# A change to a kernel

A Trainium2 kernel in raw Bass. Each change is traced through the code before it is run; then its result is given, and at the end why.

## The inputs

From the reference program:

~~~python
kernel_name = 'mk_flamingo_gated_d2_seqx_r4_598e35'
~~~

The reference program's inputs, by name, type and shape:

~~~text
x: float32 [8, 112, 256]
ctx_1024: float32 [8, 375, 256]
g_xattn: float32 [2]
g_ffn: float32 [2]
L0_ffn_w1: float32 [1024, 256]
L0_ffn_conv_w: float32 [1024, 1, 3]
L0_ffn_conv_b: float32 [1024]
L0_ffn_w2: float32 [256, 1024]
L1_xattn_Wq: float32 [256, 256]
L1_xattn_bq: float32 [256]
L1_xattn_Wk: float32 [256, 256]
L1_xattn_bk: float32 [256]
L1_xattn_Wv: float32 [256, 256]
L1_xattn_bv: float32 [256]
L1_xattn_Wo: float32 [256, 256]
L1_xattn_bo: float32 [256]
L1_ffn_input_patterns: float32 [2048, 256]
L1_ffn_process_input_weights: float32 [1024, 2048]
L1_ffn_process_values: float32 [1024, 128]
L1_ffn_output_input_weights: float32 [2048, 128]
L1_ffn_output_patterns: float32 [2048, 256]
~~~

## The kernel

This version passes the check below. Parts that the changes do not touch are left out, as marked.

~~~python
import numpy as np
import concourse.bass as bass
from concourse import mybir
from contextlib import ExitStack
F32, BF16, I32 = mybir.dt.float32, mybir.dt.bfloat16, mybir.dt.int32
ALU = mybir.AluOpType
ACT = mybir.ActivationFunctionType
AX = mybir.AxisListType
B, S, D, SC = 8, 112, 256, 375
DH = D // 128
KB, RB = 16, 24
CT = 4
T = S + KB - 1
# ... lines 14 to 26 stand in the diff
class PsumPlan:
    def __init__(self, nbanks):
# ... lines 29 to 32 left out
    def add(self, name, *banks):
        before = []
        for b in banks:
            if self.last[b] is not None and self.last[b] not in before:
                before.append(self.last[b])
        self.uses[banks[0]] += 1
        if (name if isinstance(name, str) else name[0]) not in SIGNALLED_BY_RESULT:
            self.drains[banks[0]] += 1
        g = Group(name, banks, self.uses[banks[0]], self.drains[banks[0]], before)
        for b in banks:
            self.last[b] = g
        self.groups[name] = g
    def __getitem__(self, name):
        return self.groups[name]
def plan_psum():
# ... lines 48 to 53 left out
        for half in range(2):
# ... lines 55 to 68 left out
    for b in range(B):
        for c in range(KCH):
            ring(("V", b, c))
# ... lines 72 to 78 stand in the diff
        ring(("pathT", m))
    for b in range(B):
# ... lines 81 to 85 left out
    for half in range(2):
        ring(("sxbc", half))
    for c in range(HT):
        for half in range(2):
            ring(("ffn_up", c, half))
    for half in range(2):
        ring(("hmaxT", half))
    for half in range(2):
        ring(("s2bc", half))
    for b in range(B):
        ring(("ffn_down", b))
# ... lines 97 to 119 stand in the diff
            ring(("lnT3", h, half))
    for m in range(NIT // 2):
        ring(("patT", m))
    for i in range(NIT):
        for half in range(2):
# ... lines 125 to 148 left out
    for b in range(B):
        p.add(("spread", b), b % 4)
# ... lines 151 to 157 stand in the diff
        class Region:
            def __init__(self, start):
                self.at = start
            def take(self, name, shape, dt=F32):
                size = int(np.prod(shape[1:])) * (2 if dt == BF16 else 4)
                h = nc.alloc_sbuf_tensor_at(name, list(shape), dt, offset=self.at)
                self.at += (size + 31) // 32 * 32
                return h
        top = (nc.sbuf_base + 63) // 64 * 64
        ra = Region(top)
        ident = ra.take("ident", [128, 128])
        identb = ra.take("identb", [128, 128], BF16)
# ... lines 170 to 176 stand in the diff
        iota_i = ra.take("iota_i", [128, 1], I32)
# ... lines 178 to 186 stand in the diff
        seed = ra.take("seed", [128, 48], BF16)
        eps = ra.take("eps", [128, 1])
        x = ra.take("x", [S, B, D])
        gates = ra.take("gates", [128, 4])
        tg = ra.take("tg", [128, 4])
        bn6 = ra.take("bn6", [S, B, 6])
        mv = ra.take("mv", [S, B, 2])
        sd = ra.take("sd", [S, B])
        rstd = ra.take("rstd", [S, B])
# ... lines 196 to 204 stand in the diff
        cb = ra.take("cb", [128, HT])
# ... lines 206 to 213 left out
        actscr = ra.take("actscr", [128, D])
# ... lines 215 to 227 stand in the diff
        w1n = rn.take("w1n", [128, 2048])
# ... lines 229 to 231 left out
        ln0T = rn.take("ln0T", [128, DH, TOK])
# ... lines 233 to 239 stand in the diff
        LG = rz.take("LG", [128, T, 50], BF16)
# ... lines 241 to 246 left out
        dist = Region(rd.at).take("dist", [S, B, KB, RB])
# ... lines 248 to 250 left out
        rd.at = max(rd.at, rx.at + 4 * B * KB * RB)
# ... lines 252 to 268 left out
        q2 = rf.take("q2", [128, HT, TOK], BF16)
        rt = Region(c0)
        re_ = Region(rt.at)
# ... lines 272 to 286 stand in the diff
        ln3T = r1.take("ln3T", [128, DH, TOK])
# ... lines 288 to 322 left out
        assert r1.at <= loads.at, (r1.at - c0, loads.at - c0)
        patn = loads.take("patn", [128, NIT, D])
        oiwn = loads.take("oiwn", [128, NOT, DPV])
# ... lines 326 to 334 stand in the diff
        drained = [sem(f"drained{i}") for i in range(8)]
        def fill(ins, name):
            ins.then_inc(filled[plan[name].banks[0]], 1)
        def drain(ins, name):
            ins.then_inc(drained[plan[name].banks[0]], 1)
        def wait_filled(eng, name):
            g = plan[name]
            eng.wait_ge(filled[g.banks[0]], g.nth)
        def wait_drained(eng, name):
            kind = name if isinstance(name, str) else name[0]
            if kind == "expand":
# ... lines 346 to 351 stand in the diff
                eng.wait_ge(gel_ready, 2 * name[1] + name[2] + 1)
            elif kind == "output":
                eng.wait_ge(acts_ready, 3)
            else:
                g = plan[name]
                eng.wait_ge(drained[g.banks[0]], g.nth_drain)
        def claim(eng, name):
            for g in plan[name].before:
                wait_drained(eng, g.name)
        def bank(name):
            return ps[plan[name].banks[0]]
        def bankb(name):
# ... lines 364 to 379 stand in the diff
                n[0] += 1
                ins.then_inc(s, 1)
                return n[0]
            def settle(upto=None):
                eng.wait_ge(s, n[0] if upto is None else upto)
            return did, settle
        def wait_values(eng, step):
            if step % 4 == 3:
                wait_filled(eng, ("pv", step // 4))
            else:
                eng.wait_ge(pv_part, 3 * (step // 4) + step % 4 + 1)
# ... lines 391 to 397 left out
        def _(sp):
# ... lines 399 to 416 left out
            sp.dma_start(cw[:, :, :], conv_w.rearrange("(c p) o k -> p c (o k)", p=128)).then_inc(loaded["small"], 16)
            sp.dma_start(cb[:, :], conv_b.rearrange("(c p) -> p c", p=128),
                         allow_slow_non_contiguous=True).then_inc(loaded["small"], 16)
            sp.dma_start(bvr[0:1, :], bv_in.rearrange("(o d) -> o d", o=1)).then_inc(loaded["small"], 16)
            sp.dma_start(bor[0:1, :], bo_in.rearrange("(o d) -> o d", o=1)).then_inc(loaded["small"], 16)
# ... lines 422 to 440 stand in the diff
                    wait_filled(sp, ("piwT", i - 2, NIT // 4 - 1))
                sp.dma_start(piw[:, i % 2, :], piw_in[128 * i:128 * (i + 1), :]).then_inc(loaded[f"piw{i % 2}"], 16)
            for b in range(B):
                sp.wait_ge(x_ready, 3 * B + b + 1)
                sp.dma_start(out[b], x[:, b, :]).then_inc(stored, 16)
            sp.wait_ge(stored, 16 * B)
# ... lines 447 to 455 stand in the diff
                    did(pool.memset(steps[:, r, m:m + 1], float((m + 1) * 4 ** (7 - r))))
            did(pool.memset(eps[:, :], 1e-5))
            did(pool.iota(iota_i[:, :], [[0, 1]], base=0, channel_multiplier=1))
# ... lines 459 to 461 left out
            for t in (ident, identb):
                did(pool.affine_select(out=t[:, :], in_=t[:, :], compare_op=ALU.not_equal, fill=1.0, base=0,
                                       pattern=[[-1, 128]], channel_multiplier=1))
# ... lines 465 to 472 stand in the diff
                                       pattern=[[-n, g], [0, j]], channel_multiplier=1))
                settle()
                did(pool.affine_select(out=v, in_=v, compare_op=ALU.is_ge, fill=0.0, base=n - 1,
                                       pattern=[[n, g], [0, j]], channel_multiplier=-1))
            settle()
            for a, u in zip(same, under):
# ... lines 479 to 488 stand in the diff
                settle()
# ... lines 490 to 507 stand in the diff
            tt, ts, stt = dve.tensor_tensor, dve.tensor_scalar, dve.scalar_tensor_tensor
            def layernorm(n, src, dst):
                for b in range(B):
                    if n:
                        dve.wait_ge(x_ready, (n - 1) * B + b + 1)
# ... lines 513 to 522 left out
                for b in range(B):
                    ts(dst[:, b, :], src[:, b, :], mv[:, b, 0:1], rstd[:, b:b + 1],
                       ALU.subtract, ALU.mult).then_inc(ln_ready, 1)
            dve.wait_ge(loaded["x"], 16)
# ... lines 527 to 545 stand in the diff
                    wait_filled(dve, nm)
                    drain(dve.tensor_copy(
                        ctxT[:, h, b, :].rearrange("p (k r) -> p k r", r=RB),
                        bank(nm)[:, :].rearrange("p (k r) -> p k r", r=32)[:, :, 0:RB]), nm)
            dve.wait_ge(bb_ready, 1)
# ... lines 551 to 586 left out
            at = [0, None]
# ... lines 588 to 724 left out
            for c in range(HT):
                did(tt(hs[:, c, :], hs[:, c, :], s2bc[:, :], ALU.mult))
                if c:
                    ts(q2[:, c - 1, :], hs[:, c - 1, :], MAGIC, MAGIC, ALU.add, ALU.subtract).then_inc(q2_ready, 1)
                settle()
            ts(q2[:, HT - 1, :], hs[:, HT - 1, :], MAGIC, MAGIC, ALU.add, ALU.subtract).then_inc(q2_ready, 1)
            for b in range(B):
                nm = ("ffn_down", b)
# ... lines 733 to 780 stand in the diff
                for half in range(2):
# ... lines 782 to 787 left out
            def largest(k, lanes, keep):
# ... lines 789 to 811 left out
                for r in range(16):
# ... lines 813 to 837 left out
                    step = float(4 ** (7 - r % 8))
# ... lines 839 to 903 left out
        def _(act):
            did, settle = counter(act, scl)
            fn = act.activation
# ... lines 907 to 938 left out
            for m in range(KB // 2):
                nm = ("skew", m)
                wait_filled(act, nm)
                drain(fn(skewed[:, :, 2 * m:2 * m + 2, :].rearrange("p b k r -> p k b r"),
                         bank(nm)[0:T, 0:2 * B * RB].rearrange("p (k b r) -> p k b r", k=2, b=B), ACT.Sqrt), nm)
# ... lines 944 to 955 stand in the diff
            act.wait_ge(loaded["small"], 96)
            fn(tg[:, :], gates[:, :], ACT.Tanh).then_inc(tg_ready, 1)
            act.wait_ge(ones_v_ready, 1)
# ... lines 959 to 964 left out
            for w in range(2):
                for h in range(2):
                    nm = ("ternT", w, h)
                    wait_filled(act, nm)
                    if w == 0:
# ... lines 970 to 981 stand in the diff
                wait_filled(act, nm)
                drain(fn(path[:, b, :, :].rearrange("p c s -> p (c s)"), bank(nm)[:, 0:4 * S], ACT.Copy), nm)
# ... lines 984 to 988 left out
            for c in range(HT + 1):
                if c < HT:
# ... lines 991 to 994 left out
                    fn(ct0[:, c % 2, :].rearrange("p (b s) -> p b s", b=B), hb[:, c % 2, :, 1:S + 1], ACT.Identity,
                       bias=cb[:, c:c + 1], scale=cws[:, c, 1:2]).then_inc(ct0_ready, 1)
                if c >= 1:
                    act.wait_ge(conv_done, c)
                    fn(hs[:, c - 1, :], ct0[:, (c - 1) % 2, :], ACT.Silu).then_inc(silu_done, 1)
            root(2)
            for h in range(DH):
                for half in range(2):
# ... lines 1003 to 1032 stand in the diff
                    nm = ("lnT3", h, half)
                    wait_filled(act, nm)
                    drain(fn(ln3T[:, h, 448 * half:448 * half + 448], bank(nm)[:, 0:448], ACT.Copy), nm)
# ... lines 1036 to 1070 left out
        def _(pe):
            mm, tr = pe.matmul, pe.transpose
# ... lines 1073 to 1156 left out
            for w in range(2):
                pe.wait_ge(tern_ready, w + 1)
                for h in range(2):
                    nm = ("ternT", w, h)
                    claim(pe, nm)
                    for i in range(8):
                        if w == 0:
                            src = tern[0][:, D * i + 128 * h:D * i + 128 * h + 128]
                        else:
# ... lines 1166 to 1172 stand in the diff
                    for h in range(DH):
                        ins = mm(bank(nm)[:, 0:SC], wkP[:, h, 128 * t:128 * t + 128], ctxT[:, h, b, 0:SC],
# ... lines 1175 to 1251 left out
            ln_transposes(2, "lnT2", ln2, ident)
# ... lines 1253 to 1337 stand in the diff
                nm = ("patT", m)
# ... lines 1339 to 1383 left out
            def sel_transpose(k):
# ... lines 1385 to 1388 left out
                src = sel if k == 1 else picked
# ... lines 1390 to 1476 left out
def kernel(**inputs):
# ... lines 1478 to 1480 left out
    arrays, args = {}, []
    for name in INPUTS:
        a = np.ascontiguousarray(inputs[name])
# ... lines 1484 to 1488 stand in the diff
~~~

## The check

Each version is built for the chip and then run in the instruction-level simulator with its race detector on. The run must end, and the outputs must be finite and agree with the reference within bounds. A version can fail by a data race, a semaphore race, a deadlock, NaN or inf, wrong values, a read of memory that it has not written, or a refusal by the build. The simulator fills memory that was never written with NaN and refuses most reads of bytes that still belong to an earlier tile.

## Change 1, to the kernel above

~~~diff
--- before.py
+++ after.py
@@ -14,13 +14,17 @@
 HID, HT = 1024, 8
 NH, HD = 16, 16
 KC, KCH = 125, 3
+K_PARTS = (0, 1, 0, 1, 0, 2)
+Q_PARTS = (0, 0, 1, 1, 2, 0)
+SR = HD * len(K_PARTS)
+LAG = 5
 VW = NH * (HD + 1) + 15
 NI, NP, NO, DPV = 2048, 1024, 2048, 128
 NIT, NPT, NOT = NI // 128, NP // 128, NO // 128
 BIG = 1.0e30
 MAGIC = 12582912.0
 TOK = B * S
-SIGNALLED_BY_RESULT = ("expand", "ffn_down", "pattern", "output", "spread")
+SIGNALLED_BY_RESULT = ("expand", "ffn_down", "wo", "pattern", "output", "spread")
 class Group:
     def __init__(self, name, banks, nth, nth_drain, before):
         self.name, self.banks, self.nth, self.nth_drain, self.before = name, banks, nth, nth_drain, before
@@ -72,7 +76,7 @@
     for w in range(2):
         for h in range(2):
             ring(("ternT", w, h))
-    for t in range(4):
+    for t in range(2):
         for b in range(B):
             ring(("kT", t, b))
     for m in range(3):
@@ -97,23 +101,24 @@
     for h in range(DH):
         for half in range(2):
             ring(("lnT2", h, half))
-    for t in range(4):
-        for half in range(2):
+    for half in range(2):
+        for t in range(2):
             ring(("qT", t, half))
-    for b in range(-1, B + 1):
-        for t in range(4):
-            if b + 1 < B:
-                for u in range(2):
-                    p.add(("smax", b + 1, t, u), 2 * u, 2 * u + 1)
-            if 0 <= b < B:
-                for c in range(KCH):
-                    p.add(("scoreT", b, t, c), 4 + (KCH * t + c) % 2)
-            if 0 <= b < B and t == 1:
-                p.add(("pv", b), 6)
-            if b >= 1 and t >= 1:
-                p.add((("pvT", "oT", "wo")[t - 1], b - 1), 7)
-        if b + 1 < B:
-            p.add(("negmT", b + 1), 7)
+    for f in range(-LAG - 1, 4 * B + 4):
+        if 0 <= f + LAG + 1 < 4 * B:
+            p.add(("qstack", f + LAG + 1), 3)
+        if 0 <= f + LAG < 4 * B:
+            for i in range(4):
+                p.add(("smax", f + LAG, i), (4 * (f + LAG) + i) % 3)
+        if 0 <= f < 4 * B:
+            for c in range(KCH):
+                p.add(("scoreT", f, c), 4 + (KCH * f + c) % 2)
+            if f % 4 == 1:
+                p.add(("pv", f // 4), 6)
+        if f >= 4 and f % 4 >= 1:
+            p.add((("pvT", "oT", "wo")[f % 4 - 1], f // 4 - 1), 7)
+        if 0 <= f + 1 < 4 * B:
+            p.add(("negT", f + 1), 3)
     n[0] = 0
     for h in range(DH):
         for half in range(2):
@@ -151,7 +156,7 @@
     return p
 def build_program(nc, x_in, ctx_in, g_xattn, g_ffn, w1_in, conv_w, conv_b, w2_in,
                   wq_in, bq_in, wk_in, bk_in, wv_in, bv_in, wo_in, bo_in,
-                  pat_in, piw_in, pval_in, oiw_in, opat_in, out):
+                  pat_in, piw_in, pval_in, oiw_in, opat_in, out, key_parts):
     plan = plan_psum()
     ctx = ExitStack()
     with ctx:
@@ -170,7 +175,7 @@
         ones = ra.take("ones", [128, 128])
         same = [ra.take(f"same{n}", [B * n, B * n], BF16) for n in (NIT, NPT)]
         under = [ra.take(f"under{n}", [B * n, B * n], BF16) for n in (NIT, NPT)]
-        gmask = ra.take("gmask", [128, 4])
+        pick = ra.take("pick", [128, 3, 8, SR], BF16)
         skewI = ra.take("skewI", [128, T + KB - 1])
         skewB = ra.take("skewB", [128, T + KB - 1], BF16)
         steps = ra.take("steps", [128, 8, 3])
@@ -178,9 +183,6 @@
         iota_t = ra.take("iota_t", [128, T])
         blk_i = ra.take("blk_i", [128, 1], I32)
         blk = ra.take("blk", [128, 1])
-        lane_i = ra.take("lane_i", [128, 1], I32)
-        lane = ra.take("lane", [128, 1])
-        onerow = ra.take("onerow", [128, 1])
         first_up = ra.take("first_up", [128, 1])
         last_big = ra.take("last_big", [128, 1])
         wavepad = ra.take("wavepad", [128, T])
@@ -196,9 +198,9 @@
         bb = ra.take("bb", [S, B])
         aa = ra.take("aa", [128, CT * B])
         aaT = ra.take("aaT", [CT * B, 128])
-        bqP = ra.take("bqP", [128, 4])
-        bkP = ra.take("bkP", [128, 4])
-        bqs = ra.take("bqs", [128, 4])
+        bqP = ra.take("bqP", [128, 2])
+        bkP = ra.take("bkP", [128, 2])
+        bqs = ra.take("bqs", [128, 2])
         bvr = ra.take("bvr", [1, D])
         bor = ra.take("bor", [1, D])
         cw = ra.take("cw", [128, HT, 3])
@@ -215,13 +217,15 @@
         rw = Region(ra.at)
         w1T = rw.take("w1T", [128, DH, HID], BF16)
         w2T = rw.take("w2T", [128, HT, D], BF16)
-        wqP = rw.take("wqP", [128, DH, 512])
-        wkP = rw.take("wkP", [128, DH, 512])
+        wqP = rw.take("wqP", [128, DH, D])
+        wkP = rw.take("wkP", [128, DH, D])
         wvT = rw.take("wvT", [128, DH, D])
         woT = rw.take("woT", [128, DH, D])
         piw = Region(ra.at).take("piw", [128, 2, NI])
         rk = Region(rw.at)
-        kT = rk.take("kT", [128, 4, B, SC])
+        ks = rk.take("ks", [128, 3, NH, SC], BF16)
+        kx = rk.take("kx", [128, 2, SC])
+        kp = rk.take("kp", [128, 2, 3, SC], BF16)
         v1 = rk.take("v1", [KC, KCH, B, VW])
         rn = Region(rw.at)
         wnat = rn.take("wnat", [128, 4, 2, D])
@@ -233,7 +237,7 @@
         rl = Region(rw.at)
         piwT = rl.take("piwT", [128, NIT, NP])
         ln3 = rl.take("ln3", [S, B, D])
-        c0 = rk.at
+        c0 = max(rk.at, rl.at)
         rc = Region(c0)
         ctxP = rc.take("ctxP", [128, CT, B, D])
         rz = Region(c0)
@@ -272,15 +276,16 @@
         ln2 = rt.take("ln2", [S, B, D])
         ln2T = rt.take("ln2T", [128, DH, TOK])
         E = re_.take("E", [KC, 6, 4 * S])
-        negm = re_.take("negm", [S, 2, 512])
         rt.at = max(rt.at, re_.at)
-        qT = rt.take("qT", [128, 4, TOK])
-        qm = rt.take("qm", [128, 2, 4, 4, S])
+        qx32 = rt.take("qx32", [128, 2, TOK])
+        qp = rt.take("qp", [128, 2, 3, TOK], BF16)
+        qs = rt.take("qs", [128, 3, NH, S], BF16)
+        negm = rt.take("negm", [S, NH])
+        negp = rt.take("negp", [S, 2, NH, 3], BF16)
         pvs = rt.take("pvs", [128, 4 * S])
         rs = rt.take("rs", [S, NH])
         o = rt.take("o", [S, NH, HD])
         oT = rt.take("oT", [128, DH, S])
-        gated = rt.take("gated", [S, D])
         loads = Region(max(rd.at, rf.at) - 4 * (NIT * D + NOT * DPV + NOT * D + NPT * DPV))
         assert rt.at <= loads.at
         r1 = Region(c0)
@@ -326,9 +331,7 @@
         opat = loads.take("opat", [128, NOT, D])
         pval = loads.take("pval", [128, NPT, DPV])
         assert max(rd.at, rf.at, loads.at) <= nc.sbuf_usable_end, (rd.at, rf.at, nc.sbuf_usable_end)
-        psmax = [ctx.enter_context(nc.psum_tensor(f"psmax{i}", [128, 2, 512], F32)) for i in range(2)]
-        ps = [psmax[i // 2][:, i % 2, :] for i in range(4)]
-        ps += [ctx.enter_context(nc.psum_tensor(f"ps{i}", [128, 512], F32))[:, :] for i in range(4, 8)]
+        ps = [ctx.enter_context(nc.psum_tensor(f"ps{i}", [128, 512], F32))[:, :] for i in range(8)]
         def sem(name):
             return ctx.enter_context(nc.semaphore(name))
         filled = [sem(f"filled{i}") for i in range(8)]
@@ -346,6 +349,8 @@
                 eng.wait_ge(x_ready, name[1] + 1)
             elif kind == "ffn_down":
                 eng.wait_ge(x_ready, B + name[1] + 1)
+            elif kind == "wo":
+                eng.wait_ge(x_ready, 2 * B + name[1] + 1)
             elif kind == "spread":
                 eng.wait_ge(x_ready, 3 * B + name[1] + 1)
             elif kind == "pattern":
@@ -364,16 +369,18 @@
             return ps[plan[name].banks[0]][:, :].bitcast(BF16)
         names = ("x", "ctx0", "ctx1", "ctx2", "ctx3", "again", "attnW", "ffnW", "small", "biasP", "pat", "oiw", "opat", "pval", "piw0", "piw1")
         loaded = {n: sem(f"loaded_{n}") for n in names}
-        (consts_ready, onerow_ready, pads_ready, stored, tg_ready, var_ready, sd_ready, ln_ready, bb_ready, aa_ready,
+        (consts_ready, stored, tg_ready, var_ready, sd_ready, ln_ready, bb_ready, aa_ready,
          wabs_ready, winv_ready, tern_ready, ones_v_ready, path_zero, seed_ready, path_done, x_ready, qx_ready, sx_ready, hb_ready,
-         ct0_ready, conv_done, silu_done, hmax_ready, s2_ready, q2_ready, hmax_part, negm_ready, qm_ready, praw_ready,
+         ct0_ready, conv_done, silu_done, hmax_ready, s2_ready, q2_ready, hmax_part, neg_ready, q_split, k_split, k_ones,
          pv_part, o_ready, cnt_ready, tie_ready, sel_ready, gel_ready, gel_used, acts_ready, pmx_ready, pmd_ready,
          psh_ready, pexp_ready, esel_ready, agg_ready, vec, scl, pol) = [sem(n) for n in (
-             "consts_ready onerow_ready pads_ready stored tg_ready var_ready sd_ready ln_ready bb_ready aa_ready "
+             "consts_ready stored tg_ready var_ready sd_ready ln_ready bb_ready aa_ready "
              "wabs_ready winv_ready tern_ready ones_v_ready path_zero seed_ready path_done x_ready qx_ready sx_ready hb_ready "
-             "ct0_ready conv_done silu_done hmax_ready s2_ready q2_ready hmax_part negm_ready qm_ready praw_ready "
+             "ct0_ready conv_done silu_done hmax_ready s2_ready q2_ready hmax_part neg_ready q_split k_split k_ones "
              "pv_part o_ready cnt_ready tie_ready sel_ready gel_ready gel_used acts_ready pmx_ready pmd_ready "
              "psh_ready pexp_ready esel_ready agg_ready vec scl pol").split()]
+        parts_stored = [sem(f"parts_stored{i}") for i in range(2)]
+        stack_loaded = [sem(f"stack_loaded{i}") for i in range(3)]
         def counter(eng, s):
             n = [0]
             def did(ins):
@@ -422,19 +429,39 @@
             for i, g in enumerate((g_xattn, g_ffn)):
                 sp.dma_start(gates[:, 2 * i:2 * i + 2],
                              g.rearrange("(o d) -> o d", o=1).broadcast_to([128, 2])).then_inc(loaded["small"], 16)
-            sp.wait_ge(pads_ready, 1)
             for dst, src in ((bqP, bq_in), (bkP, bk_in)):
-                for g in range(4):
-                    sp.dma_start(dst[32 * g:32 * g + HD, :],
-                                 src.rearrange("(t g d) -> g d t", t=4, g=4)[g],
-                                 allow_slow_non_contiguous=True).then_inc(loaded["biasP"], 16)
-            wait_filled(sp, ("kT", 3, B - 1))
+                sp.dma_start(dst[:, :], src.rearrange("(t p) -> p t", p=128),
+                             allow_slow_non_contiguous=True).then_inc(loaded["biasP"], 16)
+            for u in range(2 * B):
+                t, b = u // B, u % B
+                sp.wait_ge(k_split, u + 1)
+                sp.dma_start(key_parts[b, :, 128 * t:128 * t + 128, :].rearrange("c p s -> p c s"),
+                             kp[:, u % 2, :, :]).then_inc(parts_stored[u % 2], 16)
+            wait_filled(sp, ("kT", 1, B - 1))
             load_context(ctx2, [loaded["again"]] * CT)
+            def load_stack(b):
+                for j, part in enumerate(K_PARTS):
+                    sp.dma_start(ks[HD * j:HD * j + HD, b % 3, :, :],
+                                 key_parts[b, part].rearrange("(n d) s -> d n s", d=HD)
+                                 ).then_inc(stack_loaded[b % 3], 16)
+            for i in range(2):
+                sp.wait_ge(parts_stored[i], 16 * B)
+            for b in range(3):
+                load_stack(b)
             sp.wait_ge(x_ready, 2 * B)
+            wait_filled(sp, ("scoreT", 3, KCH - 1))
+            load_stack(3)
             sp.dma_start(patn[:, :, :], pat_in.rearrange("(c p) d -> p c d", p=128)).then_inc(loaded["pat"], 16)
+            wait_filled(sp, ("scoreT", 7, KCH - 1))
+            load_stack(4)
             sp.dma_start(oiwn[:, :, :], oiw_in.rearrange("(c p) d -> p c d", p=128)).then_inc(loaded["oiw"], 16)
+            wait_filled(sp, ("scoreT", 11, KCH - 1))
+            load_stack(5)
             sp.dma_start(opat[:, :, :], opat_in.rearrange("(c p) d -> p c d", p=128)).then_inc(loaded["opat"], 16)
             sp.dma_start(pval[:, :, :], pval_in.rearrange("(c p) d -> p c d", p=128)).then_inc(loaded["pval"], 16)
+            for b in range(6, B):
+                wait_filled(sp, ("scoreT", 4 * b - 9, KCH - 1))
+                load_stack(b)
             sp.wait_ge(x_ready, 3 * B)
             for i in range(NPT):
                 if i >= 2:
@@ -447,9 +474,9 @@
         @block.gpsimd
         def _(pool):
             did, settle = counter(pool, pol)
-            for t in (ident, identb, skewI, skewB, bqP, bkP):
+            for t in (ident, identb, skewI, skewB, pick):
                 did(pool.memset(t[:, :], 0.0))
-            for t in (ones, same[0], same[1], gmask):
+            for t in (ones, same[0], same[1]):
                 did(pool.memset(t[:, :], 1.0))
             for r in range(8):
                 for m in range(3):
@@ -465,8 +492,8 @@
             for t in (skewI, skewB):
                 did(pool.affine_select(out=t[:, :], in_=t[:, :], compare_op=ALU.not_equal, fill=1.0, base=KB - 1,
                                        pattern=[[-1, T + KB - 1]], channel_multiplier=1))
-            for t, n in list(zip(same, (NIT, NPT))) + [(gmask, 32)]:
-                j = 1 if t is gmask else n
+            for t, n in zip(same, (NIT, NPT)):
+                j = n
                 v = t[:, :].rearrange("p (g j) -> p g j", j=j)
                 g = v.shape[1]
                 did(pool.affine_select(out=v, in_=v, compare_op=ALU.is_ge, fill=0.0, base=0,
@@ -479,10 +506,15 @@
                 did(pool.affine_select(out=u[:, :], in_=a[:, :], compare_op=ALU.is_gt, fill=0.0, base=0,
                                        pattern=[[1, a.shape[1]]], channel_multiplier=-1))
             settle()
-            pool.memset(wqP[:, :, :], 0.0).then_inc(consts_ready, 1)
-            pool.memset(wkP[:, :, :], 0.0).then_inc(consts_ready, 1)
-            pool.wait_ge(onerow_ready, 1)
-            pool.tensor_scalar(bkP[:, :], bkP[:, :], onerow[:, 0:1], None, ALU.add).then_inc(pads_ready, 1)
+            for j, part in enumerate(Q_PARTS):
+                ins = pool.tensor_copy(pick[:, part, :, HD * j:HD * j + HD],
+                                       identb[:, :].rearrange("p (e d) -> p e d", d=HD))
+                if j < len(Q_PARTS) - 1:
+                    did(ins)
+            ins.then_inc(consts_ready, 1)
+            wait_drained(pool, ("attnWT", 3))
+            wait_filled(pool, ("dist", B - 1))
+            pool.memset(v1[:, :, :, :], 1.0).then_inc(ones_v_ready, 1)
             pool.wait_ge(winv_ready, 1)
             for i, w in enumerate((w1n, w2n)):
                 did(pool.tensor_scalar(w[:, :], w[:, :], winv[:, i:i + 1], MAGIC, ALU.mult, ALU.add))
@@ -490,18 +522,19 @@
                 did(pool.tensor_scalar(w[:, :], w[:, :], -MAGIC, 1.0, ALU.add, ALU.mult))
                 settle()
                 pool.tensor_scalar(tern[i][:, :], w[:, :], 1.0, -1.0, ALU.min, ALU.max).then_inc(tern_ready, 1)
-            wait_drained(pool, ("attnWT", 3))
-            wait_filled(pool, ("dist", B - 1))
-            pool.memset(v1[:, :, :, :], 1.0).then_inc(ones_v_ready, 1)
-            for t in range(4):
-                for half in range(2):
-                    wait_drained(pool, ("qT", t, half))
-            for b in range(B):
-                if b >= 2:
-                    wait_filled(pool, ("scoreT", b - 2, 3, KCH - 1))
-                for g in range(4):
-                    pool.tensor_scalar(qm[:, b % 2, :, g, :], qT[:, :, S * b:S * b + S], gmask[:, g:g + 1], 1.0,
-                                       ALU.mult, ALU.mult).then_inc(qm_ready, 1)
+            for u in range(2 * B):
+                wait_drained(pool, ("kT", u // B, u % B))
+                x32, part = kx[:, u % 2, :], kp[:, u % 2, :, :]
+                did(pool.tensor_tensor(x32, x32, part[:, 0, :], ALU.subtract))
+                settle()
+                if u >= 2:
+                    pool.wait_ge(parts_stored[u % 2], 16 * (u // 2))
+                did(pool.tensor_copy(part[:, 1, :], x32))
+                settle()
+                pool.tensor_tensor(part[:, 2, :], x32, part[:, 1, :], ALU.subtract).then_inc(k_split, 1)
+            pool.wait_ge(k_split, 2 * B)
+            wait_filled(pool, ("ternT", 1, 1))
+            pool.memset(ks[SR:SR + 3, :, :, :], 1.0).then_inc(k_ones, 1)
         @block.vector
         def _(dve):
             did, settle = counter(dve, vec)
@@ -527,19 +560,16 @@
             layernorm(0, x, ln0)
             dve.wait_ge(consts_ready, 1)
             did(dve.tensor_single_scalar(blk_i[:, :], iota_i[:, :], 15, ALU.bitwise_and))
-            did(dve.tensor_single_scalar(lane_i[:, :], iota_i[:, :], 31, ALU.bitwise_and))
             settle()
             did(dve.tensor_copy(blk[:, :], blk_i[:, :]))
-            did(dve.tensor_copy(lane[:, :], lane_i[:, :]))
-            settle()
-            ts(onerow[:, :], lane[:, :], float(HD), None, ALU.is_equal).then_inc(onerow_ready, 1)
+            settle()
             did(ts(first_up[:, :], blk[:, :], 0.5, BIG, ALU.is_gt, ALU.mult))
             did(ts(last_big[:, :], blk[:, :], float(KB - 1), BIG, ALU.is_equal, ALU.mult))
             did(ts(wavepad[:, :], iota_t[:, :], blk[:, 0:1], BIG, ALU.is_lt, ALU.mult))
             did(dve.memset(seed[:, :], 0.0))
             settle()
-            qs = RB - 1 - (SC - 1) % RB
-            did(ts(seed[:, 2 * qs:2 * qs + 1], blk[:, :], float(KB - 1), None, ALU.is_equal))
+            q0 = RB - 1 - (SC - 1) % RB
+            did(ts(seed[:, 2 * q0:2 * q0 + 1], blk[:, :], float(KB - 1), None, ALU.is_equal))
             for b in range(B):
                 for h in range(DH):
                     nm = ("ctxT", b, h)
@@ -733,48 +763,56 @@
                 wait_filled(dve, nm)
                 stt(x[:, b, :], bank(nm)[0:S, 0:D], sx[:, b:b + 1], x[:, b, :], ALU.mult, ALU.add).then_inc(x_ready, 1)
             layernorm(2, x, ln2)
-            for t in range(4):
-                for half in range(2):
-                    wait_filled(dve, ("qT", t, half))
-            did(dve.memset(negm[:, :, :], 0.0))
-            settle()
-            for b in range(-1, B + 1):
-                for t in range(4):
-                    if b + 1 < B:
-                        if b + 1 >= 2 and t == 0:
-                            wait_filled(dve, ("negmT", b - 1))
-                        for u in range(2):
-                            nm = ("smax", b + 1, t, u)
-                            wait_filled(dve, nm)
-                            c0_ = 128 * t + 64 * u + HD
-                            drain(dve.tensor_reduce(negm[:, (b + 1) % 2, c0_:c0_ + 33:32],
-                                                    psmax[u][0:S, :, 0:SC], AX.X, ALU.max, negate=True), nm)
-                    if b >= 1 and t == 1:
-                        nm = ("pvT", b - 1)
+            for half in range(2):
+                for t in range(2):
+                    wait_drained(dve, ("qT", t, half))
+                    cols = slice(448 * half, 448 * half + 448)
+                    did(tt(qx32[:, t, cols], qx32[:, t, cols], qp[:, t, 0, cols], ALU.subtract))
+                    settle()
+                    did(dve.tensor_copy(qp[:, t, 1, cols], qx32[:, t, cols]))
+                    settle()
+                    tt(qp[:, t, 2, cols], qx32[:, t, cols], qp[:, t, 1, cols], ALU.subtract).then_inc(q_split, 1)
+            for f in range(-LAG, 4 * B + 4):
+                b, t = f // 4 - 1, f % 4
+                u = f + LAG
+                if u < 4 * B:
+                    for i in range(4):
+                        nm = ("smax", u, i)
                         wait_filled(dve, nm)
-                        pvt = bank(nm)[0:S, :].rearrange("p (h e) -> p h e", e=32)
-                        did(dve.reciprocal(rs[:, :], pvt[:, :, HD]))
+                        n = 4 * (u % 4) + i
+                        drain(dve.tensor_reduce(negm[:, n:n + 1], bank(nm)[0:S, 0:SC], AX.X, ALU.max, negate=True), nm)
+                    if u % 4 == 3:
+                        for i in range(3):
+                            wait_drained(dve, ("smax", u, i + 1))
+                        part = negp[:, u // 4 % 2, :, :]
+                        did(dve.tensor_copy(part[:, :, 0], negm[:, :]))
                         settle()
-                        drain(tt(o[:, :, :], pvt[:, :, 0:HD], rs[:, :].unsqueeze(2).broadcast_to([S, NH, HD]),
-                                 ALU.mult), nm)
-                    if b >= 1 and t == 3:
-                        nm = ("wo", b - 1)
-                        wait_filled(dve, nm)
-                        drain(stt(x[:, b - 1, :], bank(nm)[0:S, 0:D], tg[0:S, 1:2], x[:, b - 1, :],
-                                  ALU.mult, ALU.add), nm)
-                        wait_drained(dve, nm)
-                        dve.nop().then_inc(x_ready, 1)
-                if b + 1 < B:
-                    nm = ("negmT", b + 1)
+                        did(tt(negm[:, :], negm[:, :], part[:, :, 0], ALU.subtract))
+                        settle()
+                        did(dve.tensor_copy(part[:, :, 1], negm[:, :]))
+                        settle()
+                        did(tt(negm[:, :], negm[:, :], part[:, :, 1], ALU.subtract))
+                        settle()
+                        dve.tensor_copy(part[:, :, 2], negm[:, :]).then_inc(neg_ready, 1)
+                        dve.wait_ge(neg_ready, u // 4 + 1)
+                if b >= 0 and t == 1:
+                    nm = ("pvT", b)
                     wait_filled(dve, nm)
-                    for g in range(4):
-                        q = qm[:, (b + 1) % 2, :, g, :]
-                        ins = stt(q, bank(nm)[:, 0:4 * S].rearrange("p (t s) -> p t s", t=4), gmask[:, g:g + 1], q,
-                                  ALU.mult, ALU.add)
-                        if g == 3:
-                            drain(ins, nm)
-                        else:
-                            did(ins)
+                    pvt = bank(nm)[0:S, :].rearrange("p (h e) -> p h e", e=32)
+                    did(dve.reciprocal(rs[:, :], pvt[:, :, HD]))
+                    settle()
+                    drain(tt(o[:, :, :], pvt[:, :, 0:HD], rs[:, :].unsqueeze(2).broadcast_to([S, NH, HD]),
+                             ALU.mult), nm)
+                if 0 <= f + 1 < 4 * B:
+                    nm = ("negT", f + 1)
+                    wait_filled(dve, nm)
+                    n = 4 * ((f + 1) % 4)
+                    drain(dve.tensor_copy(qs[SR:SR + 3, (f + 1) // 4 % 3, n:n + 4, :].rearrange("p n s -> p (n s)"),
+                                          bank(nm)[SR:SR + 3, 0:4 * S]), nm)
+                if b >= 0 and t == 3:
+                    nm = ("wo", b)
+                    wait_filled(dve, nm)
+                    stt(x[:, b, :], bank(nm)[0:S, 0:D], tg[0:S, 1:2], x[:, b, :], ALU.mult, ALU.add).then_inc(x_ready, 1)
             layernorm(3, x, ln3)
             a0 = cells(acts[0], NIT)
             for i in range(NIT):
@@ -944,12 +982,7 @@
             for i, dst in enumerate((wqP, wkP, wvT, woT)):
                 nm = ("attnWT", i)
                 wait_filled(act, nm)
-                if i < 2:
-                    act.wait_ge(consts_ready, 2)
-                    drain(fn(dst[:, :, :].rearrange("p h (g e) -> p h g e", e=32)[:, :, :, 0:HD],
-                             bank(nm)[:, :].rearrange("p (h g e) -> p h g e", h=DH, e=HD), ACT.Copy), nm)
-                else:
-                    drain(fn(dst[:, :, :].rearrange("p h d -> p (h d)"), bank(nm)[:, :], ACT.Copy), nm)
+                drain(fn(dst[:, :, :].rearrange("p h d -> p (h d)"), bank(nm)[:, :], ACT.Copy), nm)
             act.wait_ge(loaded["ffnW"], 32)
             did(fn(tern[0][:, :], w1n[:, :], ACT.Abs, accum_out=wabs[:, 0:1]))
             fn(tern[1][:, :], w2n[:, :], ACT.Abs, accum_out=wabs[:, 1:2]).then_inc(wabs_ready, 1)
@@ -970,12 +1003,16 @@
                         drain(fn(w1T[:, h, :], bankb(nm), ACT.Copy), nm)
                     else:
                         drain(fn(w2T[:, 4 * h:4 * h + 4, :].rearrange("p c d -> p (c d)"), bankb(nm), ACT.Copy), nm)
-            act.wait_ge(loaded["biasP"], 128)
-            for t in range(4):
-                for b in range(B):
-                    nm = ("kT", t, b)
-                    wait_filled(act, nm)
-                    drain(fn(kT[:, t, b, :], bank(nm)[:, 0:SC], ACT.Identity, bias=bkP[:, t:t + 1]), nm)
+            act.wait_ge(loaded["biasP"], 32)
+            for u in range(2 * B):
+                nm = ("kT", u // B, u % B)
+                t = u // B
+                wait_filled(act, nm)
+                if u >= 2:
+                    act.wait_ge(k_split, u - 1)
+                    act.wait_ge(parts_stored[u % 2], 16 * (u // 2))
+                did(fn(kx[:, u % 2, :], bank(nm)[:, 0:SC], ACT.Identity, bias=bkP[:, t:t + 1]))
+                drain(fn(kp[:, u % 2, 0, :], bank(nm)[:, 0:SC], ACT.Identity, bias=bkP[:, t:t + 1]), nm)
             fn(bqs[:, :], bqP[:, :], ACT.Copy, scale=HD ** -0.5).then_inc(scl, 1)
             for b in range(B):
                 nm = ("path", b)
@@ -1003,30 +1040,38 @@
                     nm = ("lnT2", h, half)
                     wait_filled(act, nm)
                     drain(fn(ln2T[:, h, 448 * half:448 * half + 448], bank(nm)[:, 0:448], ACT.Copy), nm)
-            for t in range(4):
-                for half in range(2):
+            for half in range(2):
+                for t in range(2):
                     nm = ("qT", t, half)
                     wait_filled(act, nm)
-                    drain(fn(qT[:, t, 448 * half:448 * half + 448], bank(nm)[:, 0:448], ACT.Identity,
-                             bias=bqs[:, t:t + 1], scale=HD ** -0.5), nm)
-            for b in range(B + 1):
-                for t in range(4):
-                    if b < B:
-                        step = 4 * b + t
-                        if step >= 2:
-                            wait_values(act, step - 2)
-                        for c in range(KCH):
-                            nm = ("scoreT", b, t, c)
-                            wait_filled(act, nm)
-                            drain(fn(E[:, (KCH * step + c) % 6, :], bank(nm)[0:KC, 0:4 * S], ACT.Exp), nm)
-                    if b >= 1 and t == 0:
-                        nm = ("pv", b - 1)
+                    cols = slice(448 * half, 448 * half + 448)
+                    did(fn(qx32[:, t, cols], bank(nm)[:, 0:448], ACT.Identity, bias=bqs[:, t:t + 1], scale=HD ** -0.5))
+                    drain(fn(qp[:, t, 0, cols], bank(nm)[:, 0:448], ACT.Identity, bias=bqs[:, t:t + 1],
+                             scale=HD ** -0.5), nm)
+            for f in range(-LAG - 1, 4 * B + 4):
+                b, t = f // 4 - 1, f % 4
+                u = f + LAG + 1
+                if u < 4 * B:
+                    nm = ("qstack", u)
+                    wait_filled(act, nm)
+                    n = 4 * (u % 4)
+                    drain(fn(qs[0:SR, u // 4 % 3, n:n + 4, :].rearrange("p n s -> p (n s)"), bank(nm)[0:SR, 0:4 * S],
+                             ACT.Copy), nm)
+                if 0 <= f < 4 * B:
+                    if f >= 2:
+                        wait_values(act, f - 2)
+                    for c in range(KCH):
+                        nm = ("scoreT", f, c)
                         wait_filled(act, nm)
-                        drain(fn(pvs[:, :], bank(nm)[:, 0:4 * S], ACT.Copy), nm)
-                    if b >= 1 and t == 2:
-                        nm = ("oT", b - 1)
-                        wait_filled(act, nm)
-                        drain(fn(oT[:, :, :].rearrange("p h s -> p (h s)"), bank(nm)[:, 0:DH * S], ACT.Copy), nm)
+                        drain(fn(E[:, (KCH * f + c) % 6, :], bank(nm)[0:KC, 0:4 * S], ACT.Exp), nm)
+                if b >= 0 and t == 0:
+                    nm = ("pv", b)
+                    wait_filled(act, nm)
+                    drain(fn(pvs[:, :], bank(nm)[:, 0:4 * S], ACT.Copy), nm)
+                if b >= 0 and t == 2:
+                    nm = ("oT", b)
+                    wait_filled(act, nm)
+                    drain(fn(oT[:, :, :].rearrange("p h s -> p (h s)"), bank(nm)[:, 0:DH * S], ACT.Copy), nm)
             root(3)
             for h in range(DH):
                 for half in range(2):
@@ -1166,7 +1211,7 @@
                             src = tern[1][:, HID * (i % 2) + 128 * (4 * h + i // 2):][:, 0:128]
                         ins = tr(bankb(nm)[:, 128 * i:128 * i + 128], src, identb[:, :])
                     fill(ins, nm)
-            for t in range(4):
+            for t in range(2):
                 for b in range(B):
                     nm = ("kT", t, b)
                     claim(pe, nm)
@@ -1253,85 +1298,98 @@
             for h in range(DH):
                 for half in range(2):
                     wait_drained(pe, ("lnT2", h, half))
-            for t in range(4):
-                for half in range(2):
+            for half in range(2):
+                for t in range(2):
                     nm = ("qT", t, half)
                     claim(pe, nm)
                     for h in range(DH):
                         ins = mm(bank(nm)[:, 0:448], wqP[:, h, 128 * t:128 * t + 128],
                                  ln2T[:, h, 448 * half:448 * half + 448], start=(h == 0), stop=(h == DH - 1))
                     fill(ins, nm)
-            for t in range(4):
-                for half in range(2):
-                    wait_drained(pe, ("qT", t, half))
-            def value_products(b, t):
+            def value_products(f):
+                b, t = f // 4, f % 4
                 for c in range(KCH):
-                    wait_drained(pe, ("scoreT", b, t, c))
+                    wait_drained(pe, ("scoreT", f, c))
                     for g in range(4):
                         n = 4 * t + g
                         ins = mm(bank(("pv", b))[32 * g:32 * g + 32, S * t:S * t + S],
                                  v1[:, c, b, (HD + 1) * n:(HD + 1) * n + 32],
-                                 E[:, (KCH * (4 * b + t) + c) % 6, S * g:S * g + S],
+                                 E[:, (KCH * f + c) % 6, S * g:S * g + S],
                                  start=(c == 0), stop=(c == KCH - 1))
                 if t == 3:
                     fill(ins, ("pv", b))
                 else:
                     ins.then_inc(pv_part, 1)
-            for b in range(-1, B + 1):
-                for t in range(4):
-                    if b + 1 < B:
-                        if t == 0:
-                            pe.wait_ge(qm_ready, 4 * (b + 2))
-                        for u in range(2):
-                            nm = ("smax", b + 1, t, u)
-                            claim(pe, nm)
-                            for e in range(2):
-                                ins = mm(psmax[u][0:S, e, 0:SC], qm[:, (b + 1) % 2, t, 2 * u + e, :],
-                                         kT[:, t, b + 1, :], start=True, stop=True)
-                            fill(ins, nm)
-                    if 0 <= b < B:
-                        for c in range(KCH):
-                            nm = ("scoreT", b, t, c)
-                            claim(pe, nm)
-                            if t == 0 and c == 0:
-                                wait_drained(pe, ("negmT", b))
-                            fill(mm(bank(nm)[0:KC, 0:4 * S], kT[:, t, b, KC * c:KC * c + KC],
-                                    qm[:, b % 2, t, :, :].rearrange("p g s -> p (g s)"), start=True, stop=True), nm)
-                    if 0 <= b < B and t >= 1:
-                        if t == 1:
-                            claim(pe, ("pv", b))
-                        value_products(b, t - 1)
-                    if b >= 1 and t == 0:
-                        value_products(b - 1, 3)
-                    if b >= 1 and t == 1:
-                        nm = ("pvT", b - 1)
+            pe.wait_ge(k_ones, 1)
+            for f in range(-LAG - 1, 4 * B + 4):
+                b, t = f // 4 - 1, f % 4
+                u = f + LAG + 1
+                if u < 4 * B:
+                    nm = ("qstack", u)
+                    claim(pe, nm)
+                    tile = u % 4 // 2
+                    pe.wait_ge(q_split, 2 * (u // (2 * B)) + tile + 1)
+                    for i in range(4):
+                        for part in range(3):
+                            ins = mm(bank(nm)[0:SR, S * i:S * i + S], pick[:, part, 4 * (u % 2) + i, :],
+                                     qp[:, tile, part, S * (u // 4):S * (u // 4) + S],
+                                     start=(part == 0), stop=(part == 2))
+                    fill(ins, nm)
+                u = f + LAG
+                if 0 <= u < 4 * B:
+                    wait_drained(pe, ("qstack", u))
+                    if u % 4 == 0:
+                        pe.wait_ge(stack_loaded[u // 4 % 3], 16 * len(K_PARTS) * (u // 12 + 1))
+                    for i in range(4):
+                        nm = ("smax", u, i)
                         claim(pe, nm)
-                        wait_drained(pe, ("pv", b - 1))
+                        n = 4 * (u % 4) + i
+                        fill(mm(bank(nm)[0:S, 0:SC], qs[0:SR, u // 4 % 3, n, :], ks[0:SR, u // 4 % 3, n, :],
+                                start=True, stop=True), nm)
+                if 0 <= f < 4 * B:
+                    wait_drained(pe, ("negT", f))
+                    for c in range(KCH):
+                        nm = ("scoreT", f, c)
+                        claim(pe, nm)
                         for i in range(4):
-                            ins = tr(bank(nm)[0:S, 128 * i:128 * i + 128], pvs[:, S * i:S * i + S], ident[:, :])
+                            n = 4 * t + i
+                            ins = mm(bank(nm)[0:KC, S * i:S * i + S],
+                                     ks[0:SR + 3, f // 4 % 3, n, KC * c:KC * c + KC], qs[0:SR + 3, f // 4 % 3, n, :],
+                                     start=True, stop=True)
                         fill(ins, nm)
-                    if b >= 1 and t == 2:
-                        nm = ("oT", b - 1)
-                        claim(pe, nm)
-                        of = o[:, :, :].rearrange("p h e -> p (h e)")
-                        for h in range(DH):
-                            ins = tr(bank(nm)[:, S * h:S * h + S], of[:, 128 * h:128 * h + 128], ident[0:S, 0:S])
-                        fill(ins, nm)
-                    if b >= 1 and t == 3:
-                        nm = ("wo", b - 1)
-                        claim(pe, nm)
-                        for h in range(DH):
-                            mm(bank(nm)[0:S, 0:D], oT[:, h, :], woT[:, h, :], start=(h == 0), stop=False)
-                        fill(mm(bank(nm)[0:S, 0:D], ones[0:1, 0:S], bor[0:1, :], start=False, stop=True), nm)
-                if b + 1 < B:
-                    nm = ("negmT", b + 1)
+                if b >= 0 and t == 1:
+                    nm = ("pvT", b)
                     claim(pe, nm)
-                    for t in range(4):
-                        for u in range(2):
-                            wait_drained(pe, ("smax", b + 1, t, u))
-                        ins = tr(bank(nm)[:, S * t:S * t + S], negm[:, (b + 1) % 2, 128 * t:128 * t + 128],
-                                 ident[0:S, 0:S])
+                    wait_drained(pe, ("pv", b))
+                    for i in range(4):
+                        ins = tr(bank(nm)[0:S, 128 * i:128 * i + 128], pvs[:, S * i:S * i + S], ident[:, :])
                     fill(ins, nm)
+                if b >= 0 and t == 2:
+                    nm = ("oT", b)
+                    claim(pe, nm)
+                    of = o[:, :, :].rearrange("p h e -> p (h e)")
+                    for h in range(DH):
+                        ins = tr(bank(nm)[:, S * h:S * h + S], of[:, 128 * h:128 * h + 128], ident[0:S, 0:S])
+                    fill(ins, nm)
+                if b >= 0 and t == 3:
+                    nm = ("wo", b)
+                    claim(pe, nm)
+                    for h in range(DH):
+                        mm(bank(nm)[0:S, 0:D], oT[:, h, :], woT[:, h, :], start=(h == 0), stop=False)
+                    fill(mm(bank(nm)[0:S, 0:D], ones[0:1, 0:S], bor[0:1, :], start=False, stop=True), nm)
+                if 0 <= f + 1 < 4 * B:
+                    nm = ("negT", f + 1)
+                    claim(pe, nm)
+                    pe.wait_ge(neg_ready, (f + 1) // 4 + 1)
+                    for i in range(4):
+                        n = 4 * ((f + 1) % 4) + i
+                        ins = mm(bank(nm)[SR:SR + 3, S * i:S * i + S], negp[:, (f + 1) // 4 % 2, n, :],
+                                 identb[0:S, 0:S], start=True, stop=True)
+                    fill(ins, nm)
+                if 1 <= f <= 4 * B:
+                    if (f - 1) % 4 == 0:
+                        claim(pe, ("pv", (f - 1) // 4))
+                    value_products(f - 1)
             ln_transposes(3, "lnT3", ln3, ident)
             pe.wait_ge(loaded["pat"], 16)
             for m in range(NIT // 2):
@@ -1484,5 +1542,6 @@
         arrays[f"in_{name}"] = a
         args.append(nc.dram_tensor(f"in_{name}", a.shape, mybir.dt.from_np(a.dtype), kind="ExternalInput").ap())
     args.append(nc.dram_tensor("out", (B, S, D), F32, kind="ExternalOutput").ap())
+    args.append(nc.dram_tensor("key_parts", (B, 3, D, SC), BF16, kind="Internal").ap())
     build_program(nc, *args)
     return run_bass_kernel_spmd(nc, [arrays], core_ids=[0]).results[0]["out"]
~~~

### Trace

1. Hunks in order.
- Constants `K_PARTS`, `Q_PARTS`, `SR`=96, `LAG`=5; "wo" becomes result-signalled.
- Plan: `kT`, `qT` shrink to t<2; `qstack`/`negT` on bank 3, `smax` 0-2, `scoreT` 4-5, `pv` 6, `pvT/oT/wo` 7.
- New argument `key_parts` (Internal DRAM, bf16).
- SBUF: `pick`, `ks`, `kx`, `kp`, `qx32`, `qp`, `qs`, `negp` added; `negm` moves from `re_` to `rt` and shrinks; `wqP`, `wkP`, biases shrink; `c0 = max(rk.at, rl.at)`.
- Eight single-bank PSUM tensors; a "wo" branch in `wait_drained`.
- Semaphores `neg_ready`, `q_split`, `k_split`, `k_ones`, `parts_stored[2]`, `stack_loaded[3]`.
- SP: dense bias loads, `kp` stores, `load_stack`.
- Pool: `pick` build, `v1` memset moved up, key split, ones rows.
- DVE: `qs` renamed `q0`, query split, new loop.
- ACT and PE: matching loops.

2. Space. `rk` = 36000+3008+4512+27552 = 71072; `rl` = 65536+8192 = 73728 = `c0`, against 75552 before. `pick` adds 4608, the weights free 4096. `rt` falls from 48832 to 15360+7168+10752+10752+64+192+3776 = 48064 past `c0`. The assert on `rt.at` and the one on `nc.sbuf_usable_end` loosen.

3. Aliasing with `rn`. Does the earlier `v1` memset (offset 43520, formerly 48000) hit `w1n` or `tern`? `w1n` ends at 16384. Lines 229-231 are left out, so the offsets of `tern` and `ln0T` are not printed. `wait_filled(pool, ("dist", B - 1))` still precedes the memset. `kx`/`kp` are first written after `wait_filled(act, kT)`, which on PE follows `ternT`. The `ks` ones rows follow `wait_filled(pool, ("ternT", 1, 1))` and `k_split` 16; the `ks` loads follow both `parts_stored` at 128.

4. `pick`. Zeroed, then `settle()`, then six copies into columns 16j; the last raises `consts_ready` 1. The other five are `did` and covered by the `settle()` before `tern_ready`, long before `qstack`. The removed `consts_ready` 2 wait guarded only the removed `wqP`/`wkP` memsets; ACT now writes all 512 columns. `pads_ready` goes with the padding; the bias DMAs fill [128,2] whole, 2×16 = 32 as ACT waits.

5. Key split. u=0,1: no slot waits. u=2: ACT waits `k_split` 1 and `parts_stored[0]` 16; Pool waits the same 16 before writing part 1. u=15: `k_split` 14, `parts_stored[1]` 112. Store u needs `k_split` u+1, raised after Pool saw store u-2 land, so one DMA is in flight per semaphore, as the Trainium skill, "DMA: Bandwidth & Descriptors", advises. Eight stores each give 128. Pool's read of `kx` waits on the drain of the later ACT instruction `fn(kp…)`, not on the `did` of `fn(kx…)`. The Trainium skill, "PSUM — Partial Sum Buffer", calls the ScalarE queue strict FIFO and states completion order outright only for matmuls; the increment sits on an engine instruction, not a nop, and the order rests on that FIFO. `qx32` has the same shape of dependency.

6. Stack loads. Slot 0 takes b=0,3,6, slot 1 b=1,4,7, slot 2 b=2,5, six DMAs each (96). PE waits `96*(u//12+1)`: u=0→96, u=12→192, u=20→192, u=24→288, u=28→288; all match. Reload b waits `scoreT` 4b-9, chunk 2, the last PE reader of batch b-3, and matmuls complete in order. Load 3 needs f=3 and is needed at f=7; load 7 needs f=19, needed at f=23. No cycle.

7. Query split. `q_split` counts 2·half+t+1. PE waits `2*(u//16)+tile+1`: u=0→1, u=2→2, u=16→3 (batch 4, column 448), u=31→4. The head within the tile is `4*(u%2)+i`, the global head `4*(u%4)+i`; consistent.

8. Bank 3 order is qstack(f+6), negT(f+1) in both plan and PE. `qstack(f+6)` claims negT(f), drained in DVE trip f-1, which needs only PE trip f-1. `negT(f+1)` claims qstack(f+6), ACT's first item in trip f. The claims serialise the ACT and DVE increments of `drained[3]` and their reads of the bank. `smax` i=3 reuses the bank of i=0 and waits for DVE trip f. `neg_ready` b+1 is raised at DVE f=4b-2 and awaited at PE f=4b-1; for b=0, f=-2 lies inside `range(-5, …)`.

9. ACT cycle? At f=4, ACT drains qstack 10 and scoreT 4, then waits `pv` 0, filled by `value_products(3)` at the end of PE trip 4, which needs only scoreT 3 drained. `wait_values(act, f-2)` is met in PE trip f-1 and protects `E` slots (3f+c)%6. `pvT` b (f=4b+5) claims wo(b-1) through `x_ready` 2B+b, raised by the `stt`; "wo" has no `drain` and is excluded from `drains`. `oT` claims the drain that writes `o`; `wo` claims the drain that writes `oT`. The last trip f=35 handles wo 7, giving `x_ready` 24.

10. `negm`, `negp`, `qs`. The `negm` memset is gone; four trips write all 16 columns before `wait_drained(smax,u,1..3)`, which covers the three banks. `dve.wait_ge(neg_ready, …)` precedes the next reduce. `negp` slot b%2 is rewritten at f=4b-2; its last reader negT(4b-5) was awaited at f=4b-6. `qs[0:96]` for u is rewritten after qstack u fills, later on PE than scoreT u-12; rows 96-98 likewise. scoreT f reads rows 0-98: 0-95 awaited in the `smax` step, 96-98 by `wait_drained(pe, ("negT", f))`, `ks` rows 96-98 by `k_ones`. Each byte has a writer under its name.

11. Legality. The `negT` output starts at partition 96, a tile position the Trainium skill, "TensorE: Matmul & The Clock Gate", lists. Engine operands start at 0 or 96; only DMAs start at 16j. Pool touches SBUF only; the `key_parts` DMAs are bf16 to bf16 with no cast. Outputs are at most 448 columns. The four `qstack` groups each close before the next `start`, so cleared bits harm no open sum.

12. Values. Row blocks pair k0q0, k1q0, k0q1, k1q1, k0q2, k2q0, near fp32 accuracy; `pick` selects bf16 values exactly, so the bf16 copy into `qs` is lossless. Three ones rows add the three parts of −max, taken from the same 96-row product, so the largest exponent stays at or near zero. `E` columns S·i match head 4t+g of `v1`.

13. Weighing. No printed line yields a certain fault; counts, slots and claims close. The riskiest new accesses are Pool's read of `kx` and DVE's read of `qx32`, closed by `wait_drained` on the following ACT instruction, and the moved `v1` memset, closed by the `dist` wait. A data race there is the likeliest failure, but the version is expected to pass.

Verdict before the run: it passes the check (chance of passing: 70 in 100).

### Result

The version passed the check.

## Why change 1 passed

A near version failed with a data race:

~~~text
RaceCondition: Serialization hazard (Pool instruction with Q7 core 6 writing SBUF partitions 96-111 then Pool instruction with Q7 core 0 writing SBUF partitions 96-111): the earlier instruction is Pool instruction #111 and engine Pool is only synchronized with Pool instructions through #110 when the current instruction issues; two Q7 cores both reading, or both writing, the same 16 SBUF partitions at the same time can corrupt data and hang the Pool engine (seen on trn2 hardware). Make the Pool engine wait for the earlier instruction's completion before it issues the current one.
Earlier instruction:
[cut]
~~~

From that version to this one:

~~~diff
--- before.py
+++ after.py
@@ -533,4 +533,5 @@
                 settle()
                 pool.tensor_tensor(part[:, 2, :], x32, part[:, 1, :], ALU.subtract).then_inc(k_split, 1)
+            pool.wait_ge(k_split, 2 * B)
             wait_filled(pool, ("ternT", 1, 1))
             pool.memset(ks[SR:SR + 3, :, :, :], 1.0).then_inc(k_ones, 1)
~~~

The weakest place is the new last instruction on Pool, `pool.memset(ks[SR:SR + 3, :, :, :], 1.0)`. Its operand starts at partition 96, and Q7 cores are counted from the operand's start partition, so core 0 writes partitions 96-111, as the message shows. The Pool instruction before it, `pool.tensor_tensor(part[:, 2, :], x32, part[:, 1, :], ALU.subtract).then_inc(k_split, 1)` at u=15, starts at partition 0, so core 6 writes 96-111 (6×16 = 96).

The deciding rule comes from the message: two cores must not write the same 16 partitions at once, although `kp` and `ks` share no bytes. Consecutive Pool instructions are no barrier between cores. The hazard is real on trn2.

That `tensor_tensor` raises `k_split`, no `did` with a `settle()` follows it, and `wait_filled(pool, ("ternT", 1, 1))` waits on PE alone. `pool.wait_ge(k_split, 2 * B)` needs all 16 increments, so the last split has completed before the memset issues. The instruction before it is covered by the loop's second `settle()`, which fits "synchronized with Pool instructions through #110". The message is cut before it prints the instructions. The wait is the only line that differs and the memset is the only Pool instruction after it, so in the near version the current instruction is the memset and #111 is that `tensor_tensor`.

The trace in hindsight. The pass was reached without its real risk: step 3 names "`k_split` 16" only as an aliasing guard, step 11 clears Pool with "touches SBUF only", and step 13 ranks other accesses first. Steps 5 to 10 recount correctly except one remark. Step 9, "scoreT 3 drained": before `value_products(3)`, PE trip 4 also needs other drains, among them negT 4, `smax` 9 i=0, qstack 10, which negT 5 claims, and chunk 0 of scoreT 4, which chunk 2 claims on bank 4; no cycle follows. Step 11, "Engine operands start at 0 or 96", overlooks the `pv` outputs at `32 * g`, which also start at 32 and 64; both are legal tile positions. Step 3 rested on left-out lines for `tern` and `ln0T`, step 2 on the left-out `rd` and `rf`. The result settles the `kx`, `qx32` and `v1` doubts for the simulator; the chip is not run.

To carry over. A wait on another engine's semaphore does not by itself give that order.
